# A change to a kernel

A Trainium2 kernel in raw Bass. Each change is traced through the code before it is run; then its result is given, and at the end why.

## The inputs

From the reference program:

~~~python
kernel_name = 'mk_cond_seq_d2_seqx_r4_4bc551'
~~~

The reference program's inputs, by name, type and shape:

~~~text
x: float32 [2, 1024, 288]
cond_1152: float32 [2, 288]
L0_cond_W_qkv: float32 [288, 864]
L0_cond_b_qkv: float32 [864]
L0_cond_W_proj: float32 [288, 288]
L0_cond_b_proj: float32 [288]
L0_cond_W_fc1: float32 [288, 1152]
L0_cond_b_fc1: float32 [1152]
L0_cond_W_fc2: float32 [1152, 288]
L0_cond_b_fc2: float32 [288]
L0_cond_W_ada: float32 [288, 1728]
L0_cond_b_ada: float32 [1728]
L1_cond_qkv_w: float32 [288, 864]
L1_cond_qkv_b: float32 [864]
L1_cond_proj_w: float32 [288, 288]
L1_cond_proj_b: float32 [288]
L1_cond_fc1_w: float32 [288, 1152]
L1_cond_fc1_b: float32 [1152]
L1_cond_fc2_w: float32 [1152, 288]
L1_cond_fc2_b: float32 [288]
L1_cond_ada_w: float32 [288, 1728]
L1_cond_ada_b: float32 [1728]
~~~

## The kernel

This version passes the check below. Parts that the changes do not touch are left out, as marked.

~~~python
from contextlib import ExitStack
import concourse.bass as bass
from concourse import mybir
F32 = mybir.dt.float32
F16 = mybir.dt.float16
BF16 = mybir.dt.bfloat16
ALU = mybir.AluOpType
ACT = mybir.ActivationFunctionType
AX = mybir.AxisListType
P = 128
B, L, C = 2, 1024, 288
H, D = 16, 18
FF = 4 * C
NT = B * L // P
TB = L // P
KB = 2
R = C - KB * P
EPS = 1e-6
HS, WS = 16.0, 64.0
UN = 1.0 / (HS * WS)
HG = 4
NG = B * H // HG
PARTS = 6
MR = 96
MROWS = 3 * HG
SK = PARTS * D + MROWS
KT = L // P
QC = 2
FT = FF // P
VW = 32
NW_QKV, NW_FC1, NW_FC2 = 3 * C, FF, C
def hidden_blocks_kernel(nc, x, cond, qkv_w, qkv_b, proj_w, proj_b, fc1_w, fc1_b, fc2_w, fc2_b,
                         ada_w, ada_b, identity, ones_rows, lo_rows, max_rows, zeros, out):
    gelus = [ACT.Gelu_apprx_tanh, ACT.Gelu]
    with ExitStack() as ctx:
        def sb(name, shape, dt=F32):
            return ctx.enter_context(nc.sbuf_tensor(name, shape, dt))
        def sem(name):
            return ctx.enter_context(nc.semaphore(name))
        x_sb = sb("x_sb", [P, NT, C])
        qk_sb = sb("qk_sb", [P, NT, 2 * C])
        v_sb = sb("v_sb", [P, NT, H, D + 1])
        stacks = sb("stacks", [P, 2, 2, HG, L], BF16)
        stage = sb("stage", [P, 2, TB, HG, SK], BF16)
        resid = sb("resid", [P, TB, HG * D])
        v_group = sb("v_group", [P, 2, KT, HG, VW])
        probs = sb("probs", [P, 2, HG, 512])
        w_qkv = sb("w_qkv", [P, 5, NW_QKV], F16)
# ... lines 49 to 51 left out
        w_raw = sb("w_raw", [P, FF])
        w_mask = sb("w_mask", [P, FF], F16)
        ada = sb("ada", [P, B, 6, C])
        o_cols = sb("o_cols", [P, QC, 512])
        fc2_bias = sb("fc2_bias", [P, C])
        ident = sb("ident", [P, P])
# ... lines 58 to 62 left out
        lo_row = sb("lo_row", [P, 1])
# ... lines 64 to 83 left out
        hT = [free[:, 6 * C + 320 * i:6 * C + 320 * (i + 1)].bitcast(F16).rearrange("p (k n) -> p k n", k=5)
# ... lines 85 to 89 left out
        free2 = stacks[:].rearrange("p a m h n -> p (a m h n)")
        h2T = free2[:, 0:2560].bitcast(F16).rearrange("p (k n) -> p k n", k=5)
        gs = free2[:, 2560:2560 + 2 * FT * 512].bitcast(F16).rearrange("p (f s n) -> p f s n", f=FT, s=2)
        g_sb = [free2[:, 11776 + 1024 * i:11776 + 1024 * (i + 1)].bitcast(F32) for i in range(2)]
        free3 = qk_sb[:].rearrange("p t n -> p (t n)")
        ada_w_sb = free3[0:96, 0:3 * 6 * C].rearrange("p (k n) -> p k n", k=3)
        ada_b_sb = free3[:, 3 * 6 * C:4 * 6 * C]
# ... lines 97 to 116 stand in the diff
                                                      sem("rstd_ready"))
        xn_done = [sem(f"xn_done{i}") for i in range(3)]
        xs_done = [sem(f"xs_done{i}") for i in range(3)]
        h_ready = [sem(f"h_ready{i}") for i in range(3)]
        hi_ready = [sem(f"hi_ready{i}") for i in range(3)]
        lo_ready = [sem(f"lo_ready{i}") for i in range(3)]
        turned = [sem(f"turned{i}") for i in range(3)]
        hT_ready = [sem(f"hT_ready{i}") for i in range(3)]
        qkv_mm, qk_ready, v_ready = sem("qkv_mm"), sem("qk_ready"), sem("v_ready")
        part_step, vg_ready = sem("part_step"), sem("vg_ready")
        stack_turned, stack_ready = sem("stack_turned"), sem("stack_ready")
        max_mm, max_done, neg_done, split_done = (sem("max_mm"), sem("max_done"), sem("neg_done"),
                                                  sem("split_done"))
        parts_ready, max_turned, max_row = sem("parts_ready"), sem("max_turned"), sem("max_row")
        scores_ready, probs_ready, pv_done = sem("scores_ready"), sem("probs_ready"), sem("pv_done")
        o_copied, o_turned, recip_done, o_ready = (sem("o_copied"), sem("o_turned"), sem("recip_done"),
                                                   sem("o_ready"))
        proj_mm, proj_y, x_mid = sem("proj_mm"), sem("proj_y"), sem("x_mid")
        fc1_mm, g_ready, g_hi, g_split = sem("fc1_mm"), sem("g_ready"), sem("g_hi"), sem("g_split")
        fc2_mm, fc2_y, fc2_g, x_new = sem("fc2_mm"), sem("fc2_y"), sem("fc2_g"), sem("x_new")
        out_done = sem("out_done")
        N_CONST = 8
        CONSTS = 16 * 4
        FULL, MIXED = 1, 6
        def weight_jobs(l):
            jobs = []
            for w, b, dst, n, done in ((qkv_w[l], qkv_b[l], w_qkv, NW_QKV, (qkv_mm, NT * l)),
# ... lines 144 to 147 left out
                src = [(slice(R * i, R * i + R), w[KB * P:C, :]) for i in range(3)]
                src += [(slice(3 * R + i, 3 * R + i + 1), b.rearrange("(a n) -> a n", a=1)) for i in range(2)]
                src += [(slice(3 * R + 2, P), zeros[0:R - 2, 0:n])]
                jobs.append((src, n, dst[:, 4, :], None, done))
            fc2_v = fc2_w[l].rearrange("(f p) n -> p f n", p=P)
            for f0, f1 in ((0, 4), (4, 8), (8, 9)):
                n = (f1 - f0) * C
                jobs.append(([(slice(0, P), fc2_v[:, f0:f1, :])], n,
                             w_fc2[:, 0, f0:f1, :].rearrange("p f n -> p (f n)"),
                             w_fc2[:, 1, f0:f1, :].rearrange("p f n -> p (f n)"), (fc2_mm, NT * l)))
            return jobs
# ... lines 159 to 164 stand in the diff
                if i == TB and j < 2:
                    side += [("T", 0, j + 2), ("T", 1, j + 2)]
                side.append(("S", j, i // 2, i % 2))
        SLOTS = 2 * KT
# ... lines 169 to 181 left out
        def _(sp):
            sp.dma_start(ident[:], identity).then_inc(const_in, 16)
            sp.dma_start(ones_raw[:], ones_rows).then_inc(const_in, 16)
            sp.dma_start(max_raw[:], max_rows).then_inc(const_in, 16)
            sp.dma_start(lo_row[:], lo_rows).then_inc(const_in, 16)
# ... lines 187 to 199 left out
            def load_weights(l, lo, hi):
                for i in range(lo, hi):
                    if NJ * l + i:
                        sp.wait_ge(w_ready, NJ * l + i)
                    for rows, src in JOBS[l][i][0]:
                        n = JOBS[l][i][1]
                        dst = w_raw[rows, 0:n]
                        if len(src.shape) == 3:
                            dst = dst.rearrange("p (f n) -> p f n", n=C)
                        sp.dma_start(dst, src).then_inc(w_in, 16)
# ... lines 210 to 221 left out
            for b in range(B):
                for t in range(TB):
                    sp.wait_ge(head_o, TB * b + t + 1)
                    sp.dma_start(turned_out[b, :, t * P:(t + 1) * P, :].rearrange("h p d -> p h d"),
                                 v_sb[:, TB * b + t, :, 0:D]).then_inc(o_stored, 16)
                sp.wait_ge(o_stored, 16 * TB * (b + 1))
                rows = turned_out[b].rearrange("h (a r) d -> (h a) (r d)", r=H).rearrange(
                    "(t p) (h d) -> p t h d", p=P, h=H)
                for t in range(TB):
                    sp.dma_start(v_sb[:, TB * b + t, :, 0:D], rows[:, t]).then_inc(o_loaded, 16)
            o_v = out.rearrange("b (t p) n -> p (b t) n", p=P)
            for c in range(4):
                sp.wait_ge(x_new, NT + 4 * c + 4)
                sp.dma_start(o_v[:, 4 * c:4 * c + 4, :], x_sb[:, 4 * c:4 * c + 4, :]).then_inc(out_done, 16)
            sp.wait_ge(out_done, 64)
# ... lines 237 to 243 stand in the diff
                pool.wait_ge(w_step, steps[0])
# ... lines 245 to 252 stand in the diff
                    chain(nc.gpsimd.tensor_copy(dst_hi, w_raw[:, 0:n]))
                    if dst_lo is None:
                        chain(nc.gpsimd.tensor_scalar(w_mask[:, 0:n], dst_hi, lo_row[:, 0:1], None, ALU.mult))
                        last = nc.gpsimd.tensor_tensor(dst_hi, w_raw[:, 0:n], w_mask[:, 0:n], ALU.subtract)
# ... lines 257 to 262 stand in the diff
                                        power[:], ALU.pow).then_inc(rstd_ready, 1)
            def cut_parts(src, m, order, n):
                st = stage[:, m].rearrange("p t h s -> p (t h) s")
                src4 = src.rearrange("p t (h d) -> p t h d", d=D)
                rs = resid[:].rearrange("p t (h d) -> p (t h) d", d=D)
                rs4 = resid[:].rearrange("p t (h d) -> p t h d", d=D)
                z4 = zero_col[:].unsqueeze(1).unsqueeze(1).to_broadcast([P, TB, HG, D])
                z3 = zero_col[:].unsqueeze(1).to_broadcast([P, TB * HG, D])
# ... lines 271 to 275 left out
                nc.gpsimd.tensor_tensor(rs4, src4, z4, ALU.add).then_inc(part_step, 1)
                pool.wait_ge(part_step, PSTEPS * n + 1)
                nc.gpsimd.tensor_tensor(at(first[0]), rs, z3, ALU.add).then_inc(part_step, 1)
                pool.wait_ge(part_step, PSTEPS * n + 2)
                nc.gpsimd.tensor_tensor(rs, rs, at(first[0]), ALU.subtract).then_inc(part_step, 1)
                pool.wait_ge(part_step, PSTEPS * n + 3)
                nc.gpsimd.tensor_tensor(at(first[1]), rs, z3, ALU.add).then_inc(part_step, 1)
                pool.wait_ge(part_step, PSTEPS * n + 4)
                last = nc.gpsimd.tensor_tensor(at(first[2]), rs, at(first[1]), ALU.subtract)
                for part in range(PARTS):
# ... lines 286 to 289 left out
                    for lo, hi in pieces:
                        zeros_in = zero_col[:].unsqueeze(1).to_broadcast([P, TB * HG, hi - lo])
                        last = nc.gpsimd.tensor_tensor(at(part, lo, hi), at(f, lo, hi), zeros_in, ALU.add)
                last.then_inc(part_step, 1)
            def group_parts(l, p, u, first_round):
                n = NG * l + 2 * p + u
                if first_round:
                    pool.wait_ge(qk_ready, NT * l + TB * (u + 1))
# ... lines 298 to 304 left out
                if first_round:
                    pool.wait_ge(v_ready, NT * l + TB * (u + 1))
                else:
                    pool.wait_ge(pv_done, SLOTS * (n - 1))
                nc.gpsimd.tensor_tensor(v_group[:, u, :, :, 0:D + 1],
                                        v_sb[:, TB * u:TB * (u + 1), bass.ds(p * HG, HG), :],
                                        zero_col[:].unsqueeze(1).unsqueeze(1).to_broadcast([P, TB, HG, D + 1]),
                                        ALU.add).then_inc(vg_ready, 1)
            chain(nc.gpsimd.memset(power[:], -0.5))
            chain(nc.gpsimd.memset(zero_col[:], 0.0))
# ... lines 315 to 321 stand in the diff
                        group_parts(l, 0, u, True)
                    with pool.Fori(1, HG) as p:
                        for u in range(2):
# ... lines 325 to 331 stand in the diff
                    nc.gpsimd.tensor_tensor(x_sb[:, t, :], x_sb[:, t, :], y_sb[:, t % 2, :],
                                            ALU.add).then_inc(x_mid, 1)
                add_projection(0)
                with pool.Fori(1, NT) as t:
# ... lines 336 to 340 left out
                def add_mlp(t):
                    n = NT * l + t
                    pool.wait_ge(fc2_y, n + 1)
                    nc.gpsimd.tensor_tensor(y_sb[:, t % 2, :], y_sb[:, t % 2, :], ada[:, t // TB, 5, :],
                                            ALU.mult).then_inc(fc2_g, 1)
                    pool.wait_ge(fc2_g, n + 1)
                    nc.gpsimd.tensor_tensor(x_sb[:, t, :], x_sb[:, t, :], y_sb[:, t % 2, :],
                                            ALU.add).then_inc(x_new, 1)
# ... lines 349 to 356 left out
        def _(dve):
            dve.wait_ge(const_in, CONSTS)
# ... lines 359 to 378 left out
            def normalise(ph, t, u, n, k, b, s):
                dve.wait_ge(rstd_ready, k + 1)
                nc.vector.tensor_scalar(xn[u], x_sb[:, t, :], mean_var[:, t, 0:1], rstd[:, bass.ds(t, 1)],
                                        ALU.subtract, ALU.mult).then_inc(xn_done[ph], 1)
                dve.wait_ge(xn_done[ph], n + 1)
                nc.vector.tensor_tensor(xn[u], xn[u], ada[:, b, s + 1, :], ALU.mult).then_inc(xs_done[ph], 1)
                dve.wait_ge(xs_done[ph], n + 1)
                nc.vector.tensor_tensor(hn[u], xn[u], ada[:, b, s, :], ALU.add).then_inc(h_ready[ph], 1)
            def low_part(ph, i, n):
                dve.wait_ge(hi_ready[ph], n + 1)
                nc.vector.tensor_tensor(hs4[i][:, 1, :], hn[i % 2], hs4[i][:, 0, :], ALU.subtract
                                        ).then_inc(lo_ready[ph], 1)
            def conditioning(l):
# ... lines 392 to 397 left out
                for i in range(4 * B):
# ... lines 399 to 401 left out
                    nc.vector.tensor_tensor(ada[:, b].rearrange("p s n -> p (s n)")[:, cols],
                                            bank(6 + i % 2)[:, 0:6 * C // 4], ada_b_sb[:, cols], ALU.add
                                            ).then_inc(ada_sum, 1)
                dve.wait_ge(ada_sum, 4 * B * (l + 1))
                shift, scale = ada[:, :, 0:4:3, :], ada[:, :, 1:5:3, :]
# ... lines 407 to 420 stand in the diff
                dve.wait_ge(max_mm, NS_STEPS * g + k + 1)
                nc.vector.reduce_max(row_max[:, j, i // 2, i % 2:i % 2 + 1], bank(bk), AX.X
                                     ).then_inc(max_done, 1)
            def split_maxima(g):
# ... lines 425 to 433 left out
                nc.vector.tensor_tensor(rest, neg, at[:, :, :, 0], ALU.subtract).then_inc(split_done, 1)
# ... lines 435 to 444 left out
            def normalise_o(g, p, u, c, bk):
                o = bank(bk).rearrange("p (k d) -> p k d", d=VW)
                dve.wait_ge(o_turned, QC * g + c + 1)
                nc.vector.reciprocal(o_recip[:, c].unsqueeze(2), o[:, :, D:D + 1]).then_inc(recip_done, 1)
# ... lines 449 to 466 left out
            def attention_half(l, p, u, bk, with_side):
                g, done = NG * l + 2 * p + u, 0
                for n in range(SLOTS):
# ... lines 470 to 472 left out
                    if with_side:
                        bk, done = side_slot(g + 1, 1 - u, n, bk, done)
                normalise_o(g, p, u, 1, bk % 2)
                return bk + 1
            def attention(l):
                bk, done = 0, 0
                for n in range(SLOTS):
                    bk, done = side_slot(NG * l, 0, n, bk, done)
# ... lines 481 to 492 left out
            def proj_low(l, t, u):
                dve.wait_ge(hi_ready[1], NT * l + t + 1)
                nc.vector.scalar_tensor_tensor(hs[u][:, 1, :].rearrange("p (h d) -> p h d", d=D),
                                               v_sb[:, t, :, 0:D], HS,
                                               hs[u][:, 0, :].rearrange("p (h d) -> p h d", d=D),
                                               ALU.mult, ALU.subtract).then_inc(lo_ready[1], 1)
# ... lines 499 to 503 left out
            def mlp_chunk(l, c, last):
                for f in range(FT):
                    n = FT * (4 * l + c) + f
                    dve.wait_ge(g_ready, n + 1)
                    nc.vector.tensor_scalar(gs[:, f, 0, :], g_sb[f % 2], HS, None, ALU.mult).then_inc(g_hi, 1)
# ... lines 509 to 515 left out
                    nc.vector.scalar_tensor_tensor(gs[:, f, 1, :], g_sb[f % 2], HS, gs[:, f, 0, :],
                                                   ALU.mult, ALU.subtract).then_inc(g_split, 1)
                for i in range(4 + 2):
                    if i < 4:
                        n = NT * l + 4 * c + i
                        dve.wait_ge(fc2_mm, n + 1)
                        if i > 1 or l or not isinstance(c, int) or c:
                            dve.wait_ge(x_new, n - 1)
                        nc.vector.scalar_tensor_tensor(y_sb[:, i % 2, :], bank(4 + i % 2)[:, 0:C], UN,
                                                       fc2_bias[:], ALU.mult, ALU.add).then_inc(fc2_y, 1)
                    if i > 1 and l == 0:
# ... lines 527 to 579 stand in the diff
                    if t >= 2:
                        take_projection(l, t - 2, t % 2, True)
                    if t >= 3:
                        mid_statistics(l, t - 3)
                with dve.Fori(2, TB) as i:
# ... lines 585 to 593 left out
                for i in range(4):
                    mlp_normalise(l, i, i)
                    low_part(2, i, NT * l + i)
                mlp_chunk(l, 0, False)
                with dve.Fori(1, 3) as c:
                    mlp_chunk(l, c, False)
                mlp_chunk(l, 3, True)
        @block.scalar
# ... lines 602 to 607 stand in the diff
                    act.wait_ge(turned[ph], n + 1 - gap)
                nc.scalar.activation(hs4[i][:, 0, :], hn[i % 2], ACT.Copy).then_inc(hi_ready[ph], 1)
            def take_hT(ph, u, n, dst):
# ... lines 611 to 625 stand in the diff
                nc.scalar.activation(stacks[0:SK, par, step[1], step[2], :], bank16(bk, BF16)[0:SK, :],
                                     ACT.Copy).then_inc(stack_ready, 1)
            def side_slot(g, par, n, bk, k):
                for step in sum(slot_side(n), []):
# ... lines 630 to 634 left out
            def exponents(g, n, first):
# ... lines 636 to 638 left out
                for pair in range(2):
                    act.wait_ge(scores_ready, 2 * s + pair + 1)
                    nc.scalar.activation(
                        probs[:, n % 2, 2 * pair:2 * pair + 2, :].rearrange("p h n -> p (h n)"),
                        ps[:, 2 + 2 * pair:4 + 2 * pair, :].rearrange("p b n -> p (b n)"),
                        ACT.Exp).then_inc(probs_ready, 1)
            def copy_o(g, c, first):
# ... lines 646 to 648 left out
                nc.scalar.activation(o_cols[:, c, :], bank(6 + c), ACT.Copy).then_inc(o_copied, 1)
# ... lines 650 to 672 left out
            def proj_tile(l, t, u, first):
# ... lines 674 to 676 left out
                nc.scalar.activation(hs[u][:, 0, :].rearrange("p (h d) -> p h d", d=D), v_sb[:, t, :, 0:D],
                                     ACT.Copy, scale=HS).then_inc(hi_ready[1], 1)
                take_hT(1, u, n, hT[u])
            def mlp_chunk(l, c, last):
                t1 = 4 * (c + 1)
                for f in range(FT):
                    n = FT * (4 * l + c) + f
                    act.wait_ge(fc1_mm, n + 1)
                    if l or not isinstance(c, int) or c or f > 1:
                        act.wait_ge(g_split, n if f == 0 else n - 1)
                    nc.scalar.activation(g_sb[f % 2], bank(2 + f % 2), gelus[l], scale=UN).then_inc(g_ready, 1)
                    if not last and f < 8 and f % 2 == 0:
                        high_part(2, f // 2, NT * l + t1 + f // 2, 4)
                if not last:
# ... lines 691 to 711 stand in the diff
                with act.Fori(1, TB) as i:
                    for u in range(2):
                        proj_tile(l, 2 * i + u, u, False)
                for i in range(4):
                    high_part(2, i, NT * l + i, 4 if l else 0)
                    take_hT(2, i % 2, NT * l + i, h2T[:, :, P * i:P * (i + 1)])
# ... lines 718 to 722 left out
        def _(pe):
            def turn(ph, u, n, first, parts=None):
                pe.wait_ge(lo_ready[ph], n + 1)
                if not first:
                    pe.wait_ge(hT_ready[ph], n - 1)
                at = bank16(u, F16)
                both = parts or hs[u]
                for s in range(2):
                    for k in range(KB):
                        blk = KB * s + k
                        nc.tensor.transpose(at[:, blk * P:(blk + 1) * P], both[:, s, k * P:(k + 1) * P], ident16[:])
                for i, part in enumerate((both[:, 0, KB * P:C], both[:, 1, KB * P:C], both[:, 0, KB * P:C],
                                          ones_blk[:])):
                    mm = nc.tensor.transpose(at[R * i:R * (i + 1), 4 * P:5 * P], part, ident16[:])
                mm.then_inc(turned[ph], 1)
            PRODUCTS = [(0, 0), (2, 0), (0, 2), (1, 1), (3, 1), (1, 3), (4, 4)]
            def qkv_mms(l, t, u, first):
# ... lines 740 to 753 stand in the diff
                if step[0] == "T":
                    _, m, j = step
                    k = count["T"]
                    if k == 0:
                        pe.wait_ge(part_step, 2 * PSTEPS * (g + 1))
                    for t in range(TB):
                        mm = nc.tensor.transpose(bank16(bk, BF16)[0:SK, t * P:(t + 1) * P],
                                                 stage[:, m, t, j, :], identb[:])
                    mm.then_inc(stack_turned, 1)
                    count["T"] += 1
                    return stack_ready, NT_STEPS * g + k + 1
                if step[0] == "S":
                    _, j, t, half = step
# ... lines 767 to 775 left out
                for t in range(TB):
                    mm = nc.tensor.transpose(bank16(bk, BF16)[MR:MR + MROWS, t * P:(t + 1) * P],
                                             max_parts[:, t, :], identb[:])
                mm.then_inc(max_turned, 1)
                return max_row, HG * (g + 1)
            def scores(g, u, n, pair, first):
# ... lines 782 to 787 left out
                for j in (2 * pair, 2 * pair + 1):
                    mm = nc.tensor.matmul(bank(2 + j), stacks[0:SK, u, 0, j, kt * P:(kt + 1) * P],
                                          stacks[0:SK, u, 1, j, c * 512:(c + 1) * 512], start=True, stop=True)
                mm.then_inc(scores_ready, 1)
            def weigh(g, u, n, first):
# ... lines 793 to 798 left out
                for j in range(HG):
                    mm = nc.tensor.matmul(bank(6 + c)[VW * j:VW * (j + 1), :], v_group[:, u, kt, j, :],
                                          probs[:, n % 2, j, :], start=(kt == 0), stop=(kt == KT - 1))
                mm.then_inc(pv_done, 1)
            def turn_o(g, c, bk, freed):
# ... lines 804 to 806 left out
                for q in range(TB // QC):
                    mm = nc.tensor.transpose(bank(bk)[:, q * P:(q + 1) * P], o_cols[:, c, q * P:(q + 1) * P],
# ... lines 809 to 811 left out
            def attention_half(l, p, u, bk, recent, with_side, last, first):
                g, count = NG * l + 2 * p + u, {"T": 0, "S": 0}
# ... lines 814 to 838 left out
            def attention(l):
                g0, bk, count = NG * l, 0, {"T": 0, "S": 0}
                recent = [(hT_ready[0], NT * (l + 1) - 1), (hT_ready[0], NT * (l + 1))]
                for n in range(SLOTS):
# ... lines 843 to 849 stand in the diff
                def at_start(p):
                    g = g0 + 2 * p
                    return [(max_row, HG * (g + 1)), (o_ready, QC * g)]
# ... lines 853 to 855 left out
                with pe.Fori(1, HG - 1) as p:
# ... lines 857 to 862 left out
            def proj_mms(l, t, u, first):
# ... lines 864 to 867 left out
                for i, (a, w) in enumerate(PRODUCTS):
                    mm = nc.tensor.matmul(bank(2 + u)[:, 0:C], hT[u][:, a, :], w_proj[:, w, :],
                                          start=(i == 0), stop=(i == len(PRODUCTS) - 1))
                mm.then_inc(proj_mm, 1)
            def mlp_chunk(l, c, last):
                pe.wait_ge(hT_ready[2], NT * l + 4 * (c + 1))
                for f in range(FT):
# ... lines 875 to 877 left out
                    for i, (a, w) in enumerate(PRODUCTS):
                        mm = nc.tensor.matmul(bank(2 + f % 2), w_fc1[:, w, f * P:(f + 1) * P], h2T[:, a, :],
# ... lines 880 to 885 left out
                for i in range(4):
# ... lines 887 to 889 left out
                    for f in range(FT):
                        for a, w in ((0, 0), (1, 0), (0, 1)):
                            mm = nc.tensor.matmul(bank(4 + i % 2)[:, 0:C], gs[:, f, a, i * P:(i + 1) * P],
                                                  w_fc2[:, w, f, :], start=(f == 0 and (a, w) == (0, 0)),
                                                  stop=(f == FT - 1 and (a, w) == (0, 1)))
                    mm.then_inc(fc2_mm, 1)
            def conditioning(l):
                pe.wait_ge(cond_ready, l + 1)
                pe.wait_ge(ada_in, 32 * (l + 1))
                for i in range(4 * B):
# ... lines 900 to 902 left out
                    for k in range(3):
                        mm = nc.tensor.matmul(bank(6 + i % 2)[:, 0:6 * C // 4], cond_bc[:, k * B + b, :],
                                              ada_w_sb[:, k, q * 6 * C // 4:(q + 1) * 6 * C // 4],
                                              start=(k == 0), stop=(k == 2))
                    mm.then_inc(ada_mm, 1)
            pe.wait_ge(const_ready, 1)
            for l in range(2):
# ... lines 910 to 930 stand in the diff
                for t in range(2):
                    proj_mms(l, t, t, True)
                    turn(1, t, NT * l + t + 2, False)
                with pe.Fori(2, TB) as i:
                    for u in range(2):
                        proj_mms(l, 2 * i + u - 2, u, False)
                        turn(1, u, NT * l + 2 * i + u, False)
# ... lines 938 to 942 left out
                pe.wait_ge(w_ready, NJ * (l + 1))
# ... lines 944 to 981 left out
~~~

## The check

Each version is built for the chip and then run in the instruction-level simulator with its race detector on. The run must end, and the outputs must be finite and agree with the reference within bounds. A version can fail by a data race, a semaphore race, a deadlock, NaN or inf, wrong values, a read of memory that it has not written, or a refusal by the build. The simulator fills memory that was never written with NaN and refuses most reads of bytes that still belong to an earlier tile.

## Change 1, to the kernel above

~~~diff
--- before.py
+++ after.py
@@ -97,20 +97,30 @@
         ps = ctx.enter_context(nc.psum_tensor("ps", [P, 8, 512], F32))
         def bank(i):
             return ps[:, i, :]
+        HALF = 3 * C // 2
         def bank16(i, dt):
             return ps[:, i, :].bitcast(dt)
-        prod = free2[:, 0:2 * H * H * D].bitcast(F32)
-        head_s = free2[:, 2 * H * H * D:2 * H * H * D + 2 * H * H].bitcast(F32).rearrange("p (h k) -> p h k", h=H)
-        head_e = free2[:, 10240:10240 + 2 * H * H].bitcast(F32).rearrange("p (h k) -> p h k", h=H)
-        head_1 = free2[:, 11264:11264 + 2 * H].bitcast(F32)
-        head_2 = free2[:, 11392:11392 + 2 * H].bitcast(F32)
-        head_out = free2[:, 11520:11520 + 2 * C].bitcast(F32).rearrange("p (h d) -> p h d", h=H)
+        free4 = stage[:].rearrange("p m t h s -> p (m t h s)").bitcast(F32)
+        free5 = v_group[:].rearrange("p u k h d -> p (u k h d)")
+        qk_prod = free2[:, 0:2 * D * H * H].bitcast(F32)
+        qk_pair = free2[:, 2 * D * H * H:3 * D * H * H].bitcast(F32)
+        ev_low = free4[:, 0:H // 2 * C]
+        ev_high = [free4[:, H // 2 * C:H // 2 * C + H // 4 * C],
+                   free5[:, 0:H // 4 * C]]
+        head_s = free5[:, H // 4 * C:H // 4 * C + H * H].rearrange("p (h k) -> p h k", h=H)
+        head_e = [o_cols[:, i, 0:H * H].rearrange("p (h k) -> p h k", h=H) for i in range(2)]
+        head_max = o_cols[:, 0, H * H:H * H + H]
+        head_sum = [o_cols[:, 0, H * H + H * (i + 1):H * H + H * (i + 2)] for i in range(2)]
+        head_rec = [o_cols[:, 1, H * H + H * i:H * H + H * (i + 1)] for i in range(2)]
         turned_out = nc.dram_tensor("turned_out", (B, H, L, D), F32, kind="Internal").ap()
-        head_step, head_sub, head_exp, head_o = sem("head_step"), sem("head_sub"), sem("head_exp"), sem("head_o")
+        qk_mult, qk_paired, qk_summed = sem("qk_mult"), sem("qk_paired"), sem("qk_summed")
+        head_top, head_sub, head_exp = sem("head_top"), sem("head_sub"), sem("head_exp")
+        head_total, head_inv = sem("head_total"), sem("head_inv")
+        ev_mult, ev_paired, ev_summed, head_o = sem("ev_mult"), sem("ev_paired"), sem("ev_summed"), sem("head_o")
         o_stored, o_loaded = sem("o_stored"), sem("o_loaded")
         const_in, const_ready = sem("const_in"), sem("const_ready")
         x_in, ada_in, fc2_bias_in = sem("x_in"), sem("ada_in"), sem("fc2_bias_in")
-        w_in, w_ready, w_step = sem("w_in"), sem("w_ready"), sem("w_step")
+        w_in, w_ready, w_step, w_scaled = sem("w_in"), sem("w_ready"), sem("w_step"), sem("w_scaled")
         silu_ready, cond_ready = sem("silu_ready"), sem("cond_ready")
         ada_mm, ada_sum, ada_ready = sem("ada_mm"), sem("ada_sum"), sem("ada_ready")
         stat_raw, stat_agg, stat_ready, rstd_ready = (sem("stat_raw"), sem("stat_agg"), sem("stat_ready"),
@@ -159,6 +169,16 @@
         JOBS = [weight_jobs(l) for l in range(2)]
         NJ = len(JOBS[0])
         QKV_JOBS, PROJ_JOBS, FC1_JOBS = 3, 6, 9
+        ACT_JOBS = [(0, i) for i in range(QKV_JOBS)] + [(1, i) for i in range(QKV_JOBS, NJ)]
+        LAG = 6
+        FIRST, LAST = 8, NT
+        PEELED = [n for n in range(NT + LAG + 1) if n < FIRST or n >= LAST]
+        JOB_AT = {PEELED[i + 1]: QKV_JOBS + i for i in range(NJ - QKV_JOBS)}
+        def loaded(l, i):
+            jobs = (JOBS[0] + JOBS[1])[0:NJ * l + i + 1]
+            return 16 * sum(len(job[0]) for job in jobs)
+        def scaled(l, i):
+            return sum(2 + (JOBS[a][b][3] is None) for a, b in ACT_JOBS[0:ACT_JOBS.index((l, i)) + 1])
         side = [("T", 0, 0), ("T", 1, 0), ("T", 0, 1), ("T", 1, 1)]
         for j in range(HG):
             for i in range(2 * TB):
@@ -237,7 +257,6 @@
         @block.gpsimd
         def _(pool):
             steps = [0]
-            loaded = [0]
             def chain(ins):
                 steps[0] += 1
                 ins.then_inc(w_step, 1)
@@ -245,8 +264,7 @@
             def split_weights(l, first, end):
                 for i in range(first, end):
                     src, n, dst_hi, dst_lo, (done, count) = JOBS[l][i]
-                    loaded[0] += 16 * len(src)
-                    pool.wait_ge(w_in, loaded[0])
+                    pool.wait_ge(w_in, loaded(l, i))
                     if l:
                         pool.wait_ge(done, count)
                     chain(nc.gpsimd.tensor_scalar(w_raw[:, 0:n], w_raw[:, 0:n], WS, None, ALU.mult))
@@ -257,6 +275,29 @@
                     else:
                         last = nc.gpsimd.tensor_tensor(dst_lo, w_raw[:, 0:n], dst_hi, ALU.subtract)
                     last.then_inc(w_ready, 1)
+            def finish_weights(l, i):
+                _, n, dst_hi, dst_lo, _ = JOBS[l][i]
+                pool.wait_ge(w_scaled, scaled(l, i))
+                if dst_lo is None:
+                    last = nc.gpsimd.tensor_tensor(dst_hi, w_raw[:, 0:n], w_mask[:, 0:n], ALU.subtract)
+                else:
+                    last = nc.gpsimd.tensor_tensor(dst_lo, w_raw[:, 0:n], dst_hi, ALU.subtract)
+                last.then_inc(w_ready, 1)
+            def head_step(s):
+                if not isinstance(s, int) or 0 <= s - 6 < NT:
+                    t = s - 6
+                    pool.wait_ge(ev_mult, t + 1)
+                    for i in range(2):
+                        low = ev_low[:, H // 4 * C * i:H // 4 * C * (i + 1)]
+                        nc.gpsimd.tensor_tensor(low, low, ev_high[i], ALU.add).then_inc(ev_paired, 1)
+                if not isinstance(s, int) or 0 <= s - 3 < NT:
+                    t = s - 3
+                    if not isinstance(s, int) or t > 0:
+                        pool.wait_ge(qk_summed, t)
+                    pool.wait_ge(qk_mult, t + 1)
+                    half = D // 2 * H * H
+                    nc.gpsimd.tensor_tensor(qk_pair, qk_prod[:, 0:half], qk_prod[:, half:2 * half], ALU.add
+                                            ).then_inc(qk_paired, 1)
             def invert(t, n):
                 pool.wait_ge(stat_ready, n + 1)
                 nc.gpsimd.tensor_tensor(rstd[:, bass.ds(t, 1)], mean_var[:, t, 1:2],
@@ -315,7 +356,8 @@
             pool.wait_ge(const_in, CONSTS)
             with pool.Fori(0, NT) as t:
                 invert(t, t)
-            split_weights(0, 0, QKV_JOBS)
+            for i in range(QKV_JOBS):
+                finish_weights(0, i)
             for l in range(2):
                 if l == 0:
                     for u in range(2):
@@ -325,7 +367,15 @@
                             group_parts(l, p, u, False)
                     split_weights(0, QKV_JOBS, NJ)
                 else:
-                    split_weights(1, QKV_JOBS, NJ)
+                    for s in range(NT + LAG + 1):
+                        if s == FIRST:
+                            with pool.Fori(FIRST, LAST) as n:
+                                head_step(n)
+                        if s not in PEELED:
+                            continue
+                        head_step(s)
+                        if s in JOB_AT:
+                            finish_weights(1, JOB_AT[s])
                 stats = 2 * NT * l + NT
                 def add_projection(t):
                     pool.wait_ge(proj_y, NT * l + t + 1)
@@ -407,14 +457,8 @@
                 nc.vector.tensor_scalar(shift, shift, HS, None, ALU.mult)
                 nc.vector.tensor_scalar(scale, scale, 1.0, HS, ALU.add, ALU.mult).then_inc(ada_ready, 1)
                 dve.wait_ge(ada_ready, l + 1)
-            def take_v(l, t, u):
-                dve.wait_ge(qkv_mm, NT * l + t + 1)
-                nc.vector.tensor_scalar(v_sb[:, t, :, 0:D], bank(4 + 3 * u)[:, 0:C].rearrange(
-                    "p (h d) -> p h d", d=D), UN, None, ALU.mult).then_inc(v_ready, 1)
-            def qkv_tile(l, t, u, peeled):
+            def qkv_tile(l, t, u):
                 normalise(0, t, u, NT * l + t, 2 * NT * l + t, t // TB, 0)
-                if not peeled:
-                    take_v(l, t - 2, u)
                 low_part(0, u, NT * l + t)
             def reduce_scores(g, k, bk):
                 j, i = divmod(k, 2 * TB)
@@ -527,53 +571,85 @@
                         t = 4 * c + i - 2
                         dve.wait_ge(x_new, NT * l + t + 1)
                         statistics(t, 2 * NT * (l + 1) + t)
-            def attend_heads(t):
-                q = qk_sb[:, t, 0:C].rearrange("p (h d) -> p h d", d=D)
-                k = qk_sb[:, t, C:2 * C].rearrange("p (k d) -> p k d", d=D)
-                def then(ins, i):
-                    ins.then_inc(head_step, 1)
-                    dve.wait_ge(head_step, 7 * t + i)
+            def multiply_qk(t):
+                q = qk_sb[:, t, 0:C].rearrange("p (h d) -> p d h", d=D)
+                k = qk_sb[:, t, C:2 * C].rearrange("p (k d) -> p d k", d=D)
+                if not isinstance(t, int) or t:
+                    dve.wait_ge(qk_paired, t)
                 dve.wait_ge(qk_ready, NT + t + 1)
-                qb = q.unsqueeze(2).to_broadcast([P, H, H, D])
-                kb = k.unsqueeze(1).to_broadcast([P, H, H, D])
-                then(nc.vector.tensor_tensor(prod.rearrange("p (h k d) -> p h k d", h=H, k=H), qb, kb, ALU.mult), 1)
-                then(nc.vector.tensor_reduce(head_s, prod.rearrange("p (h k d) -> p h k d", h=H, k=H),
-                                             AX.X, ALU.add), 2)
-                then(nc.vector.tensor_reduce(head_1, head_s, AX.X, ALU.max), 3)
-                nc.vector.tensor_tensor(head_s, head_s, head_1.unsqueeze(2).to_broadcast([P, H, H]),
+                nc.vector.tensor_tensor(qk_prod.rearrange("p (d h k) -> p d h k", d=D, h=H),
+                                        q.unsqueeze(3).to_broadcast([P, D, H, H]),
+                                        k.unsqueeze(2).to_broadcast([P, D, H, H]), ALU.mult).then_inc(qk_mult, 1)
+            def subtract_maxima(t):
+                sums = bank(6)[:, 0:H * H].rearrange("p (h k) -> p h k", h=H)
+                dve.wait_ge(qk_summed, t + 1)
+                nc.vector.tensor_reduce(head_max, sums, AX.X, ALU.max).then_inc(head_top, 1)
+                if not isinstance(t, int) or t:
+                    dve.wait_ge(head_exp, t)
+                dve.wait_ge(head_top, t + 1)
+                nc.vector.tensor_tensor(head_s, sums, head_max.unsqueeze(2).to_broadcast([P, H, H]),
                                         ALU.subtract).then_inc(head_sub, 1)
+            def weigh_v(t, u):
+                e = head_e[u].rearrange("p h k -> p k h")
+                dve.wait_ge(v_ready, NT + t + 1)
                 dve.wait_ge(head_exp, t + 1)
-                then(nc.vector.tensor_reduce(head_2, head_e, AX.X, ALU.add), 4)
-                then(nc.vector.reciprocal(head_1, head_2), 5)
-                eb = head_e.unsqueeze(2).to_broadcast([P, H, D, H])
-                for h0 in range(0, H, 4):
-                    vb = v_sb[:, t, :, 0:D].rearrange("p k d -> p d k").unsqueeze(1).to_broadcast([P, 4, D, H])
-                    last = nc.vector.tensor_tensor(
-                        prod[:, h0 * D * H:(h0 + 4) * D * H].rearrange("p (h d k) -> p h d k", h=4, d=D),
-                        eb[:, h0:h0 + 4], vb, ALU.mult)
-                then(last, 6)
-                then(nc.vector.tensor_reduce(head_out,
-                                             prod.rearrange("p (h d k) -> p h d k", h=H, d=D),
-                                             AX.X, ALU.add), 7)
-                nc.vector.tensor_tensor(v_sb[:, t, :, 0:D], head_out, head_1.unsqueeze(2).to_broadcast([P, H, D]),
-                                        ALU.mult).then_inc(head_o, 1)
+                nc.vector.tensor_reduce(head_sum[u], head_e[u], AX.X, ALU.add).then_inc(head_total, 1)
+                def part(dst, k0, k1):
+                    n = k1 - k0
+                    return nc.vector.tensor_tensor(
+                        dst.rearrange("p (k h d) -> p k h d", k=n, h=H),
+                        e[:, k0:k1].unsqueeze(3).to_broadcast([P, n, H, D]),
+                        v_sb[:, t, k0:k1, 0:D].unsqueeze(2).to_broadcast([P, n, H, D]), ALU.mult)
+                if not isinstance(t, int) or t:
+                    dve.wait_ge(ev_paired, 2 * t)
+                part(ev_high[0], H // 2, 3 * H // 4)
+                part(ev_high[1], 3 * H // 4, H)
+                dve.wait_ge(head_total, t + 1)
+                nc.vector.reciprocal(head_rec[u], head_sum[u]).then_inc(head_inv, 1)
+                if not isinstance(t, int) or t:
+                    dve.wait_ge(ev_summed, t)
+                part(ev_low, 0, H // 2).then_inc(ev_mult, 1)
+            def normalise_heads(t, u):
+                dve.wait_ge(head_inv, t + 1)
+                dve.wait_ge(ev_summed, t + 1)
+                nc.vector.tensor_tensor(v_sb[:, t, :, 0:D], bank(7)[:, 0:C].rearrange("p (h d) -> p h d", d=D),
+                                        head_rec[u].unsqueeze(2).to_broadcast([P, H, D]), ALU.mult
+                                        ).then_inc(head_o, 1)
+            def head_step(s, u):
+                def inside(lag):
+                    return not isinstance(s, int) or 0 <= s - lag < NT
+                if inside(0):
+                    normalise(0, s, u, NT + s, 2 * NT + s, s // TB, 0)
+                if inside(3):
+                    multiply_qk(s - 3)
+                if inside(0):
+                    low_part(0, u, NT + s)
+                if inside(4):
+                    subtract_maxima(s - 4)
+                if inside(5):
+                    weigh_v(s - 5, 1 - u)
+                if inside(6):
+                    normalise_heads(s - 6, u)
             dve.wait_ge(x_in, 16 * 6)
             with dve.Fori(0, NT) as t:
                 statistics(t, t)
             for l in range(2):
                 conditioning(l)
-                for t in range(2):
-                    qkv_tile(l, t, t, True)
-                with dve.Fori(1, TB) as i:
-                    for u in range(2):
-                        qkv_tile(l, 2 * i + u, u, False)
-                for u in range(2):
-                    take_v(l, NT - 2 + u, u)
                 if l == 0:
+                    for t in range(2):
+                        qkv_tile(l, t, t)
+                    with dve.Fori(1, TB) as i:
+                        for u in range(2):
+                            qkv_tile(l, 2 * i + u, u)
                     attention(l)
                 else:
-                    with dve.Fori(0, NT) as t:
-                        attend_heads(t)
+                    for s in range(FIRST):
+                        head_step(s, s % 2)
+                    with dve.Fori(FIRST // 2, LAST // 2) as i:
+                        for u in range(2):
+                            head_step(2 * i + u, u)
+                    for s in range(LAST, NT + LAG + 1):
+                        head_step(s, s % 2)
                     dve.wait_ge(o_loaded, 16 * NT)
                 for t in range(4):
                     proj_low(l, t, t % 2)
@@ -602,6 +678,39 @@
         def _(act):
             act.wait_ge(x_in, 16 * 6)
             nc.scalar.activation(silu_t[:], cond_t[:], ACT.Silu).then_inc(silu_ready, 1)
+            steps = [0]
+            def scale_weights(l, i):
+                src, n, dst_hi, dst_lo, (done, count) = JOBS[l][i]
+                def chain(ins):
+                    steps[0] += 1
+                    ins.then_inc(w_scaled, 1)
+                    act.wait_ge(w_scaled, steps[0])
+                act.wait_ge(w_in, loaded(l, i))
+                if l:
+                    act.wait_ge(done, count)
+                chain(nc.scalar.activation(w_raw[:, 0:n], w_raw[:, 0:n], ACT.Copy, scale=WS))
+                chain(nc.scalar.activation(dst_hi, w_raw[:, 0:n], ACT.Copy))
+                if dst_lo is None:
+                    chain(nc.scalar.activation(w_mask[:, 0:n], dst_hi, ACT.Copy, scale=lo_row[:, 0:1]))
+            def head_step(s, u):
+                def inside(lag):
+                    return not isinstance(s, int) or 0 <= s - lag < NT
+                if inside(0):
+                    high_part(0, u, NT + s, 2)
+                if inside(2):
+                    take_qkv(1, s - 2, u)
+                if inside(0):
+                    take_hT(0, u, NT + s, hT[u])
+                if inside(4):
+                    t = s - 4
+                    if not isinstance(s, int) or t > 1:
+                        act.wait_ge(ev_mult, t - 1)
+                    act.wait_ge(head_sub, t + 1)
+                    nc.scalar.activation(head_e[u].rearrange("p h k -> p (h k)"),
+                                         head_s.rearrange("p h k -> p (h k)"), ACT.Exp).then_inc(head_exp, 1)
+            act.wait_ge(const_in, CONSTS)
+            for i in range(QKV_JOBS):
+                scale_weights(0, i)
             def high_part(ph, i, n, gap):
                 act.wait_ge(h_ready[ph], n + 1)
                 if gap:
@@ -611,15 +720,19 @@
                 act.wait_ge(turned[ph], n + 1)
                 nc.scalar.activation(dst, bank16(u, F16)[:, 0:5 * P].rearrange("p (k n) -> p k n", k=5),
                                      ACT.Copy).then_inc(hT_ready[ph], 1)
-            def take_qk(l, t, u):
+            def take_qkv(l, t, u):
                 act.wait_ge(qkv_mm, NT * l + t + 1)
-                nc.scalar.activation(qk_sb[:, t, 0:C], bank(2 + 3 * u)[:, 0:C], ACT.Copy, scale=UN * D ** -0.5)
-                nc.scalar.activation(qk_sb[:, t, C:2 * C], bank(3 + 3 * u)[:, 0:C], ACT.Copy, scale=UN
+                nc.scalar.activation(qk_sb[:, t, 0:C], bank(2 + 2 * u)[:, 0:C], ACT.Copy, scale=UN * D ** -0.5)
+                k = ps[:, 2 + 2 * u:4 + 2 * u, :].rearrange("p b n -> p (b n)")[:, C:C + 2 * (512 - C)]
+                nc.scalar.activation(qk_sb[:, t, C:2 * C].rearrange("p (x n) -> p x n", x=2),
+                                     k.rearrange("p (x n) -> p x n", x=2)[:, :, 0:C // 2], ACT.Copy, scale=UN
                                      ).then_inc(qk_ready, 1)
+                nc.scalar.activation(v_sb[:, t, :, 0:D], bank(3 + 2 * u)[:, C // 2:HALF].rearrange(
+                    "p (h d) -> p h d", d=D), ACT.Copy, scale=UN).then_inc(v_ready, 1)
             def qkv_tile(l, t, u, peeled):
                 high_part(0, u, NT * l + t, 0 if peeled and l == 0 else 2)
                 if not peeled:
-                    take_qk(l, t - 2, u)
+                    take_qkv(l, t - 2, u)
                 take_hT(0, u, NT * l + t, hT[u])
             def take_stack(g, par, step, k, bk):
                 act.wait_ge(stack_turned, NT_STEPS * g + k + 1)
@@ -691,21 +804,27 @@
                     for i in range(4):
                         take_hT(2, i % 2, NT * l + t1 + i, h2T[:, :, P * i:P * (i + 1)])
             for l in range(2):
-                for t in range(2):
-                    qkv_tile(l, t, t, True)
-                with act.Fori(1, TB) as i:
+                if l == 0:
+                    for t in range(2):
+                        qkv_tile(l, t, t, True)
+                    with act.Fori(1, TB) as i:
+                        for u in range(2):
+                            qkv_tile(l, 2 * i + u, u, False)
                     for u in range(2):
-                        qkv_tile(l, 2 * i + u, u, False)
-                for u in range(2):
-                    take_qk(l, NT - 2 + u, u)
-                if l == 0:
+                        take_qkv(l, NT - 2 + u, u)
                     attention(l)
                     act.wait_ge(o_ready, QC * NG)
                 else:
-                    with act.Fori(0, NT) as t:
-                        act.wait_ge(head_sub, t + 1)
-                        nc.scalar.activation(head_e.rearrange("p h k -> p (h k)"),
-                                             head_s.rearrange("p h k -> p (h k)"), ACT.Exp).then_inc(head_exp, 1)
+                    for s in range(NT + LAG + 1):
+                        if s == FIRST:
+                            with act.Fori(FIRST // 2, LAST // 2) as i:
+                                for u in range(2):
+                                    head_step(2 * i + u, u)
+                        if s not in PEELED:
+                            continue
+                        head_step(s, s % 2)
+                        if s in JOB_AT:
+                            scale_weights(1, JOB_AT[s])
                     act.wait_ge(o_loaded, 16 * NT)
                 for t in range(2):
                     proj_tile(l, t, t, l == 0)
@@ -740,14 +859,39 @@
                 n = NT * l + t
                 pe.wait_ge(hT_ready[0], n + 1)
                 if not first:
-                    pe.wait_ge(qk_ready, n - 1)
                     pe.wait_ge(v_ready, n - 1)
                 for i, (a, w) in enumerate(PRODUCTS):
-                    for o in range(3):
-                        mm = nc.tensor.matmul(bank(2 + 3 * u + o)[:, 0:C], hT[u][:, a, :],
-                                              w_qkv[:, w, o * C:(o + 1) * C],
+                    for o in range(2):
+                        mm = nc.tensor.matmul(bank(2 + 2 * u + o)[:, 0:HALF], hT[u][:, a, :],
+                                              w_qkv[:, w, o * HALF:(o + 1) * HALF],
                                               start=(i == 0), stop=(i == len(PRODUCTS) - 1))
                 mm.then_inc(qkv_mm, 1)
+            def head_step(s, u):
+                def inside(lag):
+                    return not isinstance(s, int) or 0 <= s - lag < NT
+                if inside(2):
+                    qkv_mms(1, s - 2, u, isinstance(s, int) and s - 2 < 2)
+                if inside(6):
+                    t = s - 6
+                    if not isinstance(s, int) or t:
+                        pe.wait_ge(head_o, t)
+                    for k in range(H // 2):
+                        if k % (H // 4) == 0:
+                            pe.wait_ge(ev_paired, 2 * t + 1 + k // (H // 4))
+                        mm = nc.tensor.matmul(bank(7)[:, 0:C], ident[:], ev_low[:, k * C:(k + 1) * C],
+                                              start=(k == 0), stop=(k == H // 2 - 1))
+                    mm.then_inc(ev_summed, 1)
+                if inside(0):
+                    turn(0, u, NT + s, isinstance(s, int) and s < 2)
+                if inside(3):
+                    t = s - 3
+                    if not isinstance(s, int) or t:
+                        pe.wait_ge(head_sub, t)
+                    pe.wait_ge(qk_paired, t + 1)
+                    for d in range(D // 2):
+                        mm = nc.tensor.matmul(bank(6)[:, 0:H * H], ident[:], qk_pair[:, d * H * H:(d + 1) * H * H],
+                                              start=(d == 0), stop=(d == D // 2 - 1))
+                    mm.then_inc(qk_summed, 1)
             def side_step(g, par, step, count, bk, freed):
                 sem_freed, value = freed
                 pe.wait_ge(sem_freed, value)
@@ -843,7 +987,6 @@
                     for step in sum(slot_side(n), []):
                         recent.append(side_step(g0, 0, step, count, bk % 2, recent.pop(0)))
                         bk += 1
-                pe.wait_ge(qk_ready, NT * (l + 1))
                 pe.wait_ge(v_ready, NT * (l + 1))
                 scores(g0, 0, 0, 0, True)
                 scores(g0, 0, 0, 1, True)
@@ -910,21 +1053,30 @@
                 conditioning(l)
                 if l:
                     pe.wait_ge(fc2_y, NT * l)
-                turn(0, 0, NT * l, True)
-                turn(0, 1, NT * l + 1, True)
-                pe.wait_ge(w_ready, NJ * l + QKV_JOBS)
-                qkv_mms(l, 0, 0, True)
-                turn(0, 0, NT * l + 2, False)
-                qkv_mms(l, 1, 1, True)
-                turn(0, 1, NT * l + 3, False)
-                with pe.Fori(2, TB) as i:
+                if l == 0:
+                    turn(0, 0, 0, True)
+                    turn(0, 1, 1, True)
+                    pe.wait_ge(w_ready, QKV_JOBS)
+                    qkv_mms(l, 0, 0, True)
+                    turn(0, 0, 2, False)
+                    qkv_mms(l, 1, 1, True)
+                    turn(0, 1, 3, False)
+                    with pe.Fori(2, TB) as i:
+                        for u in range(2):
+                            qkv_mms(l, 2 * i + u - 2, u, False)
+                            turn(0, u, 2 * i + u, False)
                     for u in range(2):
-                        qkv_mms(l, 2 * i + u - 2, u, False)
-                        turn(0, u, NT * l + 2 * i + u, False)
-                for u in range(2):
-                    qkv_mms(l, NT - 2 + u, u, False)
-                if l == 0:
+                        qkv_mms(l, NT - 2 + u, u, False)
                     attention(l)
+                else:
+                    pe.wait_ge(w_ready, NJ + QKV_JOBS)
+                    for s in range(FIRST):
+                        head_step(s, s % 2)
+                    with pe.Fori(FIRST // 2, LAST // 2) as i:
+                        for u in range(2):
+                            head_step(2 * i + u, u)
+                    for s in range(LAST, NT + LAG + 1):
+                        head_step(s, s % 2)
                 pe.wait_ge(w_ready, NJ * l + PROJ_JOBS)
                 for t in range(2):
                     turn(1, t, NT * l + t, True)
~~~

### Trace

1. Hunks in order.
- PSUM and scratch: adds `HALF = 432`. Head scratch moves to `free2` (`qk_prod`, `qk_pair`), `free4` over `stage`, `free5` over `v_group`, and `o_cols`. Adds new semaphores.
- Schedule tables: `ACT_JOBS`, `PEELED`, `JOB_AT`, `loaded`, `scaled`.
- Pool: `finish_weights` and `head_step`. Three layer-0 jobs and nine layer-1 jobs are shared with ACT.
- DVE: `take_v` is removed, `attend_heads` is split into pieces, and a pipelined `head_step` is added.
- ACT: `scale_weights`, `take_qkv` (now also v), `head_step`.
- PE: QKV goes to two banks per tile (2..5). Identity matmuls go to banks 6 and 7. The waits on `qk_ready` are removed.

2. Space inside the aliases. `stacks` holds 2*2*4*1024 = 16384 bf16. `qk_prod` takes 0:9216 and `qk_pair` takes 9216:13824. `stage` holds 2*8*4*120 = 7680 bf16 = 3840 fp32. `ev_low` is 0:2304 and `ev_high[0]` is 2304:3456. `v_group` holds 2048 fp32. `ev_high[1]` is 0:1152 and `head_s` is 1152:1408. The `o_cols` slices end at 304 of 512. Everything fits, and no two of these regions overlap.

3. Is `hT` under one of them? `free[:, 6*C+320*i ...].bitcast(F16)` yields 640 halves from 320 elements, so `free` is fp32 and at least 2368 wide. `v_group` (2048) and `o_cols` (1024) are too narrow, and `stage` is bf16. The definition is left out, and the printed sizes of `stage` and `stacks` do not settle it. `stage`, `v_group` and `o_cols` serve attention, which runs only in layer 0.

4. QKV columns. Bank 2+2u gets columns 0..431 and bank 3+2u gets 432..863. q is 0:288 of the first bank. The k pattern starts at 288, has two rows of 224 and keeps 144 of each: 288..431, then 512..655, which is 0..143 of the second bank. v is 144:432 of that bank. All 864 columns are covered, and 432 fp32 fit one bank.

5. Dropped `qk_ready` waits on PE. ACT issues q, k, then v with `v_ready`. ScalarE is a strict FIFO, and v is the last reader of both banks, so `pe.wait_ge(v_ready, n - 1)` covers the earlier reads. The same holds before `scores`.

6. Does ACT overwrite `hT[u]` while PE reads it? At step s ACT runs `high_part(s)`, then `take_qkv(s-2)` waiting for `qkv_mm >= NT+s-1`, then `take_hT(s)`. The matmuls on that parity have ended by then. Closed.

7. qk chain, tile t. DVE multiplies at step t+3 after `qk_paired >= t`. Pool waits for `qk_summed >= t` and `qk_mult >= t+1`. PE waits for `head_sub >= t` and `qk_paired >= t+1`. DVE then reduces bank 6 at step t+4 after `qk_summed >= t+1`. Each of `qk_prod`, `qk_pair` and bank 6 has both its full and its free wait. The sum is right: halves of 9*256 = 2304 are added, then nine matmuls of 256 columns accumulate with start at d=0 and stop at d=8.

8. Softmax chain. `head_s` is rewritten after `head_exp >= t`. `head_e[t%2]` is rewritten after `ev_mult >= t-1`, meaning tile t-2 is multiplied and its sum taken earlier on DVE. Parities: ACT at s=t+4 uses u=t%2, DVE `weigh_v(s-5, 1-u)` gives t%2, and `normalise_heads(s-6, u)` gives t%2. Same-engine reads are fenced by `head_top`, `head_total` and `head_inv`, as the Trainium skill's VectorE page requires for a read after write.

9. Is `head_rec[u]` overwritten early? Tile t is read at step t+6; tile t+2 writes it at step t+7, later in the same strict FIFO. That is a write after a read. `dve.wait_ge(head_total, ...)` right before the reciprocal waits for a reduce issued after that read, and so covers it: closed.

10. ev chain. DVE writes both high parts after `ev_paired >= 2*t` and low after `ev_summed >= t`. Pool adds keys 8..11 onto 0..3 and 12..15 onto 4..7. PE waits for 2t+1 at k=0 and 2t+2 at k=4, and bank 7 is free at `head_o >= t`. The eight blocks of 288 sum all 16 keys. The final multiply reads one PSUM and one SBUF input, and GpSimd never touches PSUM.

11. Deadlock by steps, middle s=10. PE: `qkv_mms(8)` needs hT from ACT step 8. The ev sum for tile 4 needs pool step 10, which needs `ev_mult >= 5` from DVE step 9. `turn(10)` needs DVE `low_part(10)`, which needs ACT `high_part(10)`. Then `qk_paired >= 8` comes from pool 10 after DVE `multiply_qk(7)`, and `head_sub >= 7` comes from DVE step 10's subtract of tile 6, fed by PE step 9. DVE's last wait, `ev_summed >= 5`, is met early in PE step 10. ACT's `head_sub >= 7` comes from DVE step 10, while DVE only needs `head_exp >= 6`, from ACT step 9. No cycle.

12. Ends. At s=0..7 the negative tiles are skipped. `Fori(4, 8)` covers 8..15, with every tile index at least 2. At 16..22, lag 2 ends at 17, lag 3 at 18, lag 4 at 19, lag 5 at 20 and lag 6 at 21. Each tile is processed once.

13. Weight jobs. NJ is 12. `JOB_AT` puts jobs 3..9 at steps 1..7, 10 at step 16 and 11 at step 17. ACT at step s needs its load, hence pool's finish at the previous job step. Pool's `head_step` there needs no later ACT work. Could SP be stuck on `head_o` before loading? The printed SP code after the head loop has only output stores, so the loads precede it. SP may store late, at step 16, but nobody inside the pipeline waits on `o_stored`.

14. `w_raw` and `w_mask`. ACT writes job i only after `w_in` for job i, whose DMA waited for the prior `w_ready`, so pool's read has ended. `scaled` adds 2 or 3 per job in ACT's call order, matching the chain. Layer-1 jobs 0..2 are outside `ACT_JOBS`; the call that splits them is in left-out pool lines.

15. Operands. `ACT.Copy` with `scale=lo_row[:, 0:1]` is new. The ScalarE page gives scale as immediate or per-partition pointer, but the ScalarE activation tables page notes separate operand handling for Copy. `lo_row` is loaded before `act.wait_ge(const_in, CONSTS)` passes: four DMAs, 64. fp32 matmuls with an fp32 moving operand already appear in `conditioning`.

16. Old PSUM contents. Banks 6 and 7 hold conditioning sums. DVE reads them before any layer-1 normalise, and the first new matmul there depends on that normalise. Banks 2..5 are released through the layer-0 MLP chain and `fc2_y`. Store and reload of `v_sb` still hang on `head_o` and `o_stored`.

17. Weighing. No fault was found. The riskiest new access is `ev_low`, shared by DVE, Pool and PE, and closed by `dve.wait_ge(ev_summed, t)`. Remaining risks are the Copy with pointer scale and aliases in left-out lines. The forecast is a pass.

Verdict before the run: it passes the check (chance of passing: 84 in 100).

### Result

The version passed the check.

## Why change 1 passed

A near version failed with a data race:

~~~text
PsumBankConflict: PSUM bank conflict (core 0): Activation READ(ps) and the earlier DVE READ(ps) both use PSUM bank 3, partitions 0-31, and nothing orders them: the earlier instruction is DVE instruction #96 and engine Activation is only synchronized with DVE instructions through #95.
Prior Instruction I-980 : DVE TensorScalarPtr out=[dt.float32@v_sb_set:R[DVE_tmp_978][[4864, 128], [19, 16], [1, 18]]] in=[dt.float32@ps_set+1680:[[4096, 128], [1, 288]], 0.0009765625] op0=AluOpType.mult reverse0=False op1=AluOpType.bypass reverse1=False apply_transpose=False is_tensor_scalar_addr=False is_scalar_tensor_tensor=False is_tensor_tensor_scan=False negate_second_output=False  update:S[v_ready]++1
[cut]
~~~

From that version to this one (the hunks that bear on the fault; 2 others are left out):

~~~diff
--- before.py
+++ after.py
@@ -458,12 +458,6 @@
                 nc.vector.tensor_scalar(scale, scale, 1.0, HS, ALU.add, ALU.mult).then_inc(ada_ready, 1)
                 dve.wait_ge(ada_ready, l + 1)
-            def take_v(l, t, u):
-                dve.wait_ge(qkv_mm, NT * l + t + 1)
-                nc.vector.tensor_scalar(v_sb[:, t, :, 0:D], bank(3 + 2 * u)[:, C // 2:HALF].rearrange(
-                    "p (h d) -> p h d", d=D), UN, None, ALU.mult).then_inc(v_ready, 1)
-            def qkv_tile(l, t, u, peeled):
+            def qkv_tile(l, t, u):
                 normalise(0, t, u, NT * l + t, 2 * NT * l + t, t // TB, 0)
-                if not peeled:
-                    take_v(l, t - 2, u)
                 low_part(0, u, NT * l + t)
             def reduce_scores(g, k, bk):
@@ -598,6 +592,7 @@
             def weigh_v(t, u):
                 e = head_e[u].rearrange("p h k -> p k h")
+                dve.wait_ge(v_ready, NT + t + 1)
                 dve.wait_ge(head_exp, t + 1)
-                nc.vector.tensor_reduce(head_sum, head_e[u], AX.X, ALU.add).then_inc(head_total, 1)
+                nc.vector.tensor_reduce(head_sum[u], head_e[u], AX.X, ALU.add).then_inc(head_total, 1)
                 def part(dst, k0, k1):
                     n = k1 - k0
@@ -628,6 +623,4 @@
                 if inside(3):
                     multiply_qk(s - 3)
-                if inside(2):
-                    take_v(1, s - 2, u)
                 if inside(0):
                     low_part(0, u, NT + s)
@@ -645,10 +638,8 @@
                 if l == 0:
                     for t in range(2):
-                        qkv_tile(l, t, t, True)
+                        qkv_tile(l, t, t)
                     with dve.Fori(1, TB) as i:
                         for u in range(2):
-                            qkv_tile(l, 2 * i + u, u, False)
-                    for u in range(2):
-                        take_v(l, NT - 2 + u, u)
+                            qkv_tile(l, 2 * i + u, u)
                     attention(l)
                 else:
@@ -708,5 +699,5 @@
                     high_part(0, u, NT + s, 2)
                 if inside(2):
-                    take_qk(1, s - 2, u)
+                    take_qkv(1, s - 2, u)
                 if inside(0):
                     take_hT(0, u, NT + s, hT[u])
@@ -730,5 +721,5 @@
                 nc.scalar.activation(dst, bank16(u, F16)[:, 0:5 * P].rearrange("p (k n) -> p k n", k=5),
                                      ACT.Copy).then_inc(hT_ready[ph], 1)
-            def take_qk(l, t, u):
+            def take_qkv(l, t, u):
                 act.wait_ge(qkv_mm, NT * l + t + 1)
                 nc.scalar.activation(qk_sb[:, t, 0:C], bank(2 + 2 * u)[:, 0:C], ACT.Copy, scale=UN * D ** -0.5)
@@ -737,8 +728,10 @@
                                      k.rearrange("p (x n) -> p x n", x=2)[:, :, 0:C // 2], ACT.Copy, scale=UN
                                      ).then_inc(qk_ready, 1)
+                nc.scalar.activation(v_sb[:, t, :, 0:D], bank(3 + 2 * u)[:, C // 2:HALF].rearrange(
+                    "p (h d) -> p h d", d=D), ACT.Copy, scale=UN).then_inc(v_ready, 1)
             def qkv_tile(l, t, u, peeled):
                 high_part(0, u, NT * l + t, 0 if peeled and l == 0 else 2)
                 if not peeled:
-                    take_qk(l, t - 2, u)
+                    take_qkv(l, t - 2, u)
                 take_hT(0, u, NT * l + t, hT[u])
             def take_stack(g, par, step, k, bk):
@@ -819,5 +812,5 @@
                             qkv_tile(l, 2 * i + u, u, False)
                     for u in range(2):
-                        take_qk(l, NT - 2 + u, u)
+                        take_qkv(l, NT - 2 + u, u)
                     attention(l)
                     act.wait_ge(o_ready, QC * NG)
@@ -867,5 +860,4 @@
                 pe.wait_ge(hT_ready[0], n + 1)
                 if not first:
-                    pe.wait_ge(qk_ready, n - 1)
                     pe.wait_ge(v_ready, n - 1)
                 for i, (a, w) in enumerate(PRODUCTS):
@@ -996,5 +988,4 @@
                         recent.append(side_step(g0, 0, step, count, bk % 2, recent.pop(0)))
                         bk += 1
-                pe.wait_ge(qk_ready, NT * (l + 1))
                 pe.wait_ge(v_ready, NT * (l + 1))
                 scores(g0, 0, 0, 0, True)
~~~

The easiest place to break is the second QKV bank. With `HALF = 3 * C // 2`, k fills columns 288 to 431 of bank 2+2u and the first 144 of bank 3+2u, and v fills columns 144 to 431 of that same bank. The k copy and the v copy therefore both read bank 3+2u.

The near version left v to DVE in `take_v`. Its message shows a DVE read at `ps_set+1680`; 1680 = 3*512 + 144, which is v in bank 3. It conflicts with an Activation read of bank 3, likely the k copy in `take_qk`. Both waited only for `qkv_mm`, so nothing ordered them. The Trainium skill's PSUM page states the rule: two engines reading one bank and quadrant together collide, reads included.

This version issues v as `nc.scalar.activation(v_sb[:, t, :, 0:D], bank(3 + 2 * u)[:, C // 2:HALF]...` after the k copy on the same ScalarE queue. PE reuses the banks after `pe.wait_ge(v_ready, n - 1)`, and DVE now has `dve.wait_ge(v_ready, NT + t + 1)` before multiplying by v. The kernel before the change kept v in its own bank, `bank(4 + 3 * u)`.

The trace in hindsight. The forecast was right. Step 5 came closest to deciding it: q, k and v copied in order on ScalarE, with `v_ready` freeing the banks for PE. One phrase there is false: "v is the last reader of both banks". v reads only bank 3+2u; it is the last copy issued, and bank 2+2u is last read by k. Step 4 places k and v in one bank, but neither it nor step 5 says that two engines must therefore not read that bank unordered, and no step names DVE's new `v_ready` wait. Step 3 on `free`, step 13 on the loads and step 14 on layer-1 jobs 0 to 2 rest on left-out lines. The pass settles for the checker the Copy with pointer scale and the alias doubt of step 17; the chip is not run.

To carry over. When matmul outputs are repacked into fewer PSUM banks, list every engine that reads each bank; if two outputs now share a bank and quadrant, their readers need one in-order engine or a wait between them, reads included.
